# A change to a kernel

A Trainium2 kernel in Tile. Each change is traced through the code before it is run; then its result is given, and at the end why.

## The inputs

From the reference program:

~~~python
kernel_name = 'mk_decoder_preln_d2_seqx_r8_9a8519'
~~~

The reference program's inputs, by name, type and shape:

~~~text
x: float32 [16, 256, 128]
ctx_1024: float32 [16, 64, 128]
L0_attn_Wq: float32 [128, 1024]
L0_attn_Wk: float32 [128, 1024]
L0_attn_Wv: float32 [128, 1024]
L0_attn_Wo: float32 [1024, 128]
L0_attn_bo: float32 [128]
L0_xattn_W_lin: float32 [256, 128]
L0_xattn_b_lin: float32 [128]
L0_xattn_W_gate: float32 [256, 128]
L0_xattn_b_gate: float32 [128]
L0_ffn_ln_gamma: float32 [128]
L0_ffn_ln_beta: float32 [128]
L0_ffn_router_w: float32 [128, 8]
L0_ffn_gate_up_w: float32 [8, 128, 1024]
L0_ffn_down_w: float32 [8, 512, 128]
L0_ffn_shared_gate_up_w: float32 [128, 256]
L0_ffn_shared_down_w: float32 [128, 128]
L1_attn_qkv_w: float32 [384, 128]
L1_attn_qkv_b: float32 [384]
L1_attn_out_w: float32 [128, 128]
L1_attn_out_b: float32 [128]
L1_xattn_w_q: float32 [128, 128]
L1_xattn_w_kv: float32 [256, 128]
L1_xattn_w_out: float32 [128, 128]
L1_xattn_b_out: float32 [128]
L1_ffn_gate_w: float32 [128, 8]
L1_ffn_wg: float32 [8, 128, 64]
L1_ffn_wu: float32 [8, 128, 64]
L1_ffn_wd: float32 [8, 64, 128]
L1_ffn_sg: float32 [128, 128]
L1_ffn_su: float32 [128, 128]
L1_ffn_sd: float32 [128, 128]
~~~

## The kernel

This version passes the check below. Parts that the changes do not touch are left out, as marked.

~~~python
import math
from contextlib import ExitStack
import concourse.bass as bass
import concourse.tile as tile
from concourse import mybir
from concourse.masks import make_identity
from concourse._compat import with_exitstack
F32 = mybir.dt.float32
I32 = mybir.dt.int32
AF = mybir.ActivationFunctionType
ALU = mybir.AluOpType
AX = mybir.AxisListType
PSUM = bass.MemoryType.PSUM
P = 128
B, N, D = 16, 256, 128
S = 64
T = B * N
CH = 512
NCHUNK = T // CH
TPC = CH // P
H = 16
E = 8
NT = T // P
NTILE = 2 * NT + E - 1
EARLY_C = 6
EARLY = -(-(2 * CH * EARLY_C - E * (P - 1)) // P)
LATE = NTILE - EARLY
# ... lines 28 to 33 stand in the diff
    for i in range(n + max(lags)):
        for stage, lag in zip(stages, lags):
# ... lines 36 to 39 left out
    for piece in background:
        piece()
@with_exitstack
def kernel_body(ctx: ExitStack, tc: tile.TileContext, a: dict, out: bass.AP):
# ... lines 44 to 47 left out
    small = ctx.enter_context(tc.tile_pool(name="small", bufs=4))
    def load(pool, shape, src, tag, queue=None):
        t = pool.tile(list(shape), F32, tag=tag, name=tag)
        (queue or nc.sync).dma_start(t, src)
        return t
    def row_of(src):
        return src.rearrange("(o d) -> o d", o=1).partition_broadcast(P)
# ... lines 55 to 57 left out
    def load_x(c):
        nc.sync.dma_start(
# ... lines 60 to 67 stand in the diff
    nc.vector.memset(ones, 1.0)
    nhalf = const.tile([P, TPC], F32, tag="nhalf", name="nhalf")
# ... lines 70 to 72 left out
    def layernorm_stats(src, tag):
# ... lines 74 to 84 left out
    def normalise(dst, src, tag):
        mv, rstd = layernorm_stats(src, tag)
        for t in range(TPC):
            nc.vector.tensor_scalar(
                dst[:, t, :], src[:, t, :], mv[:, t, 0:1], rstd[:, t : t + 1],
                ALU.subtract, ALU.mult,
            )
# ... lines 92 to 98 stand in the diff
            xn = work.tile([P, TPC, D], F32, tag="xn", name=f"xn_{tag}")
        normalise(xn, x[c], tag)
# ... lines 101 to 107 stand in the diff
            return small.tile(list(shape), F32, tag=f"r{nt}_{what}", name=f"{what}_{tag}", bufs=2)
        def first_max(src, k, dst):
            m = new(f"m{k}", (P, nt))
            nc.vector.tensor_reduce(m, src, AX.X, ALU.max)
            eq = new(f"eq{k}")
            nc.vector.tensor_tensor(eq, src, bc(m), ALU.is_equal)
# ... lines 114 to 120 stand in the diff
            return m, dst
        m1, oh1 = first_max(lg, 1, out1)
        yield None
        rest = new("rest")
        nc.vector.scalar_tensor_tensor(rest, oh1, -BIG, lg, ALU.mult, ALU.add)
        m2, oh2 = first_max(rest, 2, out2)
        dm = new("dm", (P, nt))
        nc.vector.tensor_tensor(dm, m2, m1, ALU.subtract)
        yield oh1, oh2, dm
    def shares(dm, w1, w2, e2):
        nc.scalar.activation(e2, dm, AF.Exp)
        nc.vector.tensor_scalar(w1, e2, 1.0, None, ALU.add)
        nc.vector.reciprocal(w1, w1)
        nc.vector.tensor_tensor(w2, e2, w1, ALU.mult)
    def route(lg, tag):
        oh1, oh2, dm = list(choice(lg, TPC, tag))[-1]
        def new(what):
            return small.tile([P, TPC], F32, tag=f"r_{what}", name=f"{what}_{tag}", bufs=2)
        w1, w2, e2 = new("w1"), new("w2"), new("e2")
# ... lines 140 to 147 left out
    def logits_of(psum_pool, ptag, srcT, rw, tag):
# ... lines 149 to 153 left out
        lg = small.tile([P, TPC, E], F32, tag="r_lg", name=f"lgs_{tag}", bufs=2)
        nc.vector.tensor_copy(lg, pl)
        return lg
    def weights_T(dst, psum_pool, ptag, comb, tag):
        pc = psum_pool.tile([E, CH], F32, tag=ptag, name=f"cT_{tag}")
        for t in range(TPC):
# ... lines 160 to 169 stand in the diff
    with ExitStack() as ph:
        DH = 64
        NPAIR = H // 2
        apool = ph.enter_context(tc.tile_pool(name="w_a0", bufs=1))
        wq = load(apool, [P, H * DH], a["L0_attn_Wq"], "wq", nc.scalar)
        wk = load(apool, [P, H * DH], a["L0_attn_Wk"], "wk", nc.scalar)
        bob = load(apool, [P, D], row_of(a["L0_attn_bo"]), "bob")
# ... lines 177 to 193 left out
        bet = load(wpool, [P, 1], a["L0_ffn_ln_beta"].rearrange("(d o) -> d o", o=1), "bet")
        rw0 = load(wpool, [P, E], a["L0_ffn_router_w"], "rw0")
        sgu0 = load(wpool, [P, 2 * P], a["L0_ffn_shared_gate_up_w"], "sgu0")
        sdn0 = load(wpool, [P, D], a["L0_ffn_shared_down_w"], "sdn0")
        for c in range(2, NCHUNK):
            load_x(c)
# ... lines 200 to 218 stand in the diff
            "dn0",
        )
        strip = apool.tile([P, H, 2 * P], F32, tag="strip", name="strip0")
        def bias_strips():
            disti, dist = strip[:, H - 1, :].bitcast(I32), strip[:, H - 2, :]
            nc.gpsimd.iota(disti, [[-1, 2 * P]], base=P, channel_multiplier=1)
            nc.vector.tensor_copy(dist, disti)
            base = (2.0**8) ** (1.0 / H)
            for h in (*range(H - 2), H - 1, H - 2):
# ... lines 228 to 230 left out
                nc.gpsimd.affine_select(
                    strip[:, h, :], strip[:, h, :], [[-1, 2 * P]], ALU.is_ge, BIG,
                    base=P, channel_multiplier=1,
                )
        xtp = ph.enter_context(tc.tile_pool(name="xt_a0", bufs=2))
        qkvp = ph.enter_context(tc.tile_pool(name="qkv_a0", bufs=2))
        pp = ph.enter_context(tc.tile_pool(name="p_a0", bufs=8))
        ps_s = ph.enter_context(tc.tile_pool(name="ps_s0", bufs=4, space=PSUM))
        ps_m = ph.enter_context(tc.tile_pool(name="ps_m0", bufs=3, space=PSUM))
# ... lines 240 to 242 left out
        def stats(c, t0, what="a0"):
            if t0 == 0:
                lnv[what, c] = small.tile(
                    [P, TPC, 2], F32, tag=f"ln_mv_{what}", name=f"mv_{what}_{c}", bufs=2
                )
            for t in (t0, t0 + 1):
                st = small.tile([P, 6], F32, tag="ln_st0", name=f"st_{what}_{c}_{t}")
                nc.vector.bn_stats(st, x[c][:, t, :])
                nc.vector.bn_aggr(lnv[what, c][:, t, :], st)
        def root(c, what, scale=1.0, shift=LN_EPS):
# ... lines 253 to 257 left out
        def centred(c, what, dst, engine):
            mv, rstd = lnv[what, c], lnv["r", what, c]
            for t in range(TPC):
                engine.tensor_scalar(
                    dst[:, t, :], x[c][:, t, :], mv[:, t, 0:1], rstd[:, t : t + 1],
                    ALU.subtract, ALU.mult,
                )
        def shifted(c, what, dst):
            mv, rstd = lnv[what, c], lnv["r", what, c]
            nb = small.tile([P, TPC], F32, tag="nb", name=f"nb_{what}_{c}", bufs=2)
# ... lines 268 to 274 stand in the diff
            root(c, "a0")
            lnv[c] = work.tile([P, TPC, D], F32, tag="xn", name=f"xn_a0_{c}")
            centred(c, "a0", lnv[c], engine or nc.gpsimd)
        def biased(c):
            nc.gpsimd.tensor_tensor(
                x[c], x[c], bob.unsqueeze(1).to_broadcast([P, TPC, D]), ALU.add
# ... lines 281 to 385 left out
        def values(u):
# ... lines 387 to 389 left out
            for jt, c0 in ((0, 0), (1, P)):
                for h in (2 * pair, 2 * pair + 1):
                    rows = slice((h % 2) * DH, (h % 2 + 1) * DH)
# ... lines 393 to 405 left out
        ctxT = wpool.tile([P, B * S], F32, tag="ctxT", name="ctxT")
        half_of = wpool.tile([P, 2], F32, tag="half_of", name="half_of")
        before = wpool.tile([P, P], F32, tag="before", name="before")
        first = wpool.tile([P, E], F32, tag="first", name="first")
        chosen = fp.tile([P, 2, NT, E], F32, tag="chosen", name="chosen")
        slot = fp.tile([P, 2, NT], F32, tag="slot", name="slot")
        slot_in = fp.tile([P, 2, NT], I32, tag="slot_in", name="slot_in")
# ... lines 413 to 419 stand in the diff
        tab_b = fp.tile([1, 2, LATE], I32, tag="tab_b", name="tab_b")
        puts, tabled, room = [], {}, {"m": ps_m}
        def front_constants():
            nc.gpsimd.affine_select(
                half_of, ones[:, 0:2], [[-S, 2]], ALU.is_ge, 0.0, base=0, channel_multiplier=1
            )
            nc.gpsimd.affine_select(
                half_of, half_of, [[S, 2]], ALU.is_ge, 0.0, base=S - 1, channel_multiplier=-1
            )
            nc.gpsimd.affine_select(
                before, ones[:, 0:P], [[1, P]], ALU.is_ge, 0.0, base=-1, channel_multiplier=-1
            )
            for dst, step, base in ((first, T, 0), (rev, -1, E)):
# ... lines 433 to 445 stand in the diff
                ALU.is_ge, 0.0, base=-1, channel_multiplier=0,
            )
# ... lines 448 to 460 left out
        def front_pieces(c):
            seqs = (2 * c, 2 * c + 1)
            t0 = c * TPC
            g = {}
            def held(what, shape, bufs=1):
                g[what] = fp.tile(list(shape), F32, tag=what, name=f"{what}_{c}", bufs=bufs)
                return g[what]
# ... lines 468 to 528 left out
                nc.vector.tensor_tensor(g["ex"], g["ex"], g.pop("sp"), ALU.mult)
# ... lines 530 to 562 left out
                    x[c], g["xn"], 0.5, x[c], ALU.mult, ALU.add
                )
# ... lines 565 to 571 stand in the diff
                held("xT", (P, CH))
                nc.scalar.activation(g["xT"], g.pop("tp"), AF.Identity, bias=bet, scale=gam)
# ... lines 574 to 578 left out
                    )
            def p_logits():
# ... lines 581 to 587 stand in the diff
            def p_second():
                oh1, oh2, dm = next(g["choice"])
                nc.vector.tensor_copy(gap[:, t0 : t0 + TPC], dm)
# ... lines 591 to 602 left out
            def p_pos():
                ts = slice(t0, t0 + TPC)
                row = held("row", (P, TPC, E))
# ... lines 606 to 608 left out
                for k in range(2):
                    at = held("at", (P, TPC, E), 2)
# ... lines 611 to 684 left out
        def new(what, shape):
            return fp.tile(list(shape), F32, tag=f"t_{what}", name=f"t_{what}")
        def mm_counts(tiles_seen):
            ps = tabled["ps"] = room["m"].tile(
                [P, E], F32, tag="m", name=f"counts_{tiles_seen}"
            )
            nc.tensor.matmul(ps, ones, seen[:, tiles_seen, :], start=True, stop=True)
        def tiles_of(what, less):
            cnt = new("cnt", (P, E))
            nc.vector.tensor_scalar(cnt, tabled.pop("ps"), -float(less), None, ALU.add)
# ... lines 695 to 699 left out
            nc.vector.tensor_reduce(num, big, AX.X, ALU.add)
        def starts_of(what, num):
            sq = new("sq", (P, E, E))
            nc.vector.tensor_tensor(
                sq, num.unsqueeze(1).to_broadcast([P, E, E]), lower, ALU.mult
            )
# ... lines 706 to 711 stand in the diff
            else:
                nc.vector.tensor_tensor(d, done[0:1, :], start[0:1, :], ALU.subtract)
                nc.vector.tensor_scalar(d, d, float(P), None, ALU.mult)
# ... lines 715 to 735 stand in the diff
            return row
        def early_pieces():
            def table():
                tiles_of("num_a", P - 1)
                starts_of("start_a", tabled["num_a"])
            def table2():
                start = tabled["start_a"]
                row = entries(tab_a, EARLY, start, None)
                nc.vector.tensor_copy(tab_a[:, 1, :], row)
                done = tabled["done"] = new("done", (P, E))
# ... lines 746 to 749 left out
        def late_pieces():
            def table():
                tiles_of("num_b", 0)
                left = new("left", (P, E))
                nc.vector.tensor_tensor(left, tabled["num_b"], tabled["done"], ALU.subtract)
                starts_of("start_b", left)
                tabled["left"] = left
            def table2():
                row = entries(tab_b, LATE, tabled["start_b"], tabled["done"])
# ... lines 759 to 811 stand in the diff
        with tc.manual_schedule(engines=ordered):
            for t0 in (0, 2):
                stats(0, t0)
            normed(0, nc.vector)
# ... lines 816 to 826 left out
            side = {}
            def plan(first, pieces):
                for k, piece in enumerate(pieces):
                    side.setdefault(first + k, []).append(piece)
# ... lines 831 to 839 left out
            for i in range(steps):
# ... lines 841 to 894 left out
                if at(1):
                    exponentials(at(1), 1)
                if at(5):
# ... lines 898 to 909 stand in the diff
            return (tab_a, i) if i < EARLY else (tab_b, i - EARLY)
        def fetch(i):
            tab, k = entry(i)
            r = nc.values_load(
# ... lines 914 to 920 stand in the diff
            tab, k = entry(i)
# ... lines 922 to 938 stand in the diff
                tab[0:1, 0, k : k + 1], engines=[mybir.EngineType.PE], min_val=0, max_val=E - 1
            )
            state[i]["e"] = e
            xT, gu = state[i].pop("xT"), state[i].pop("gu")
            for what, pool, lo in (("g", ps_g, 0), ("u", ps_u, F0)):
                ps = state[i][what] = pool.tile(
# ... lines 945 to 958 left out
        def down(i):
            s = state[i]
            ps = s["y"] = ps_m.tile([P, D], F32, tag="m", name=f"y0_{i}")
            for f in range(NF0):
                nc.tensor.matmul(
                    ps, s["hT"][:, f, :],
                    dn0[:, bass.ds(s["e"], 1), f, :].rearrange("p e d -> p (e d)"),
# ... lines 966 to 974 stand in the diff
                weights(i)
            for i in range(AHEAD):
# ... lines 977 to 979 left out
            for i in range(NTILE + 2):
# ... lines 981 to 992 left out
                if 0 <= i - 2 < NTILE:
                    down(i - 2)
                if i + 1 < NTILE:
                    turned(i + 1)
                if i < NTILE:
                    gated(i)
# ... lines 999 to 1135 stand in the diff
                st = small.tile([P, 6], F32, tag="ln_st0", name=f"st_a1_{b}_{t}")
                nc.vector.bn_stats(st, x[b // 2][:, b % 2 * 2 + t, :])
                nc.vector.bn_aggr(lnv[b][:, t, :], st)
        def normed(b, engine=None):
            mv = lnv.pop(b)
            ve = small.tile([P, 2], F32, tag="ln_ve1", name=f"ve_a1_{b}", bufs=2)
            nc.gpsimd.tensor_scalar(ve, mv[:, :, 1], LN_EPS, None, ALU.add)
            rstd = small.tile([P, 2], F32, tag="ln_rstd1", name=f"rstd_a1_{b}", bufs=2)
            nc.gpsimd.tensor_tensor(rstd, ve, nhalf[:, 0:2], ALU.pow)
            xn = lnv[b] = xtp.tile([P, 2, D], F32, tag="xn1", name=f"xn_a1_{b}")
            xs = x[b // 2][:, tiles_of(b), :]
            for t in range(2):
                (engine or nc.gpsimd).tensor_scalar(
                    xn[:, t, :], xs[:, t, :], mv[:, t, 0:1], rstd[:, t : t + 1],
# ... lines 1150 to 1156 stand in the diff
            xn = lnv.pop(b)
            for t in range(2):
                nc.tensor.transpose(ps[:, t * P : (t + 1) * P], xn[:, t, :], ident)
        def turned(b):
            xnT[b] = xtp.tile([P, N], F32, tag="xnT", name=f"xnT1_{b}")
            nc.scalar.copy(xnT[b], m_of.pop(("x", b)))
# ... lines 1163 to 1175 left out
        def qk_out(b, which, g0):
            ps = m_of.pop(("qk", b, which, g0))
            for u in range(2):
                dst = qk[b][which][:, g0 + u, :]
# ... lines 1180 to 1212 left out
                on[b] = qkvp.tile([P, 2, H, DH1], F32, tag="on", name=f"on1_{b}")
# ... lines 1214 to 1221 left out
            ps = m_of["on", b] = ps_m.tile([P, 2, P], F32, tag="m", name=f"onT1_{b}")
# ... lines 1223 to 1233 left out
        def y_out(b):
            xs = x[b // 2][:, (b % 2) * 2 : (b % 2) * 2 + 2, :]
# ... lines 1236 to 1238 left out
        def scores(u):
# ... lines 1240 to 1243 left out
            for it in range(2):
                for h, g, r in heads_of(s4):
                    rows = slice(r * 32, (r + 1) * 32)
# ... lines 1247 to 1250 left out
        def greatest(u, i):
            b, h = u[0], heads_of(u[1])[i][0]
            ps = ps_of.pop((b, h))
            pr = pr_of[b, h] = pp.tile([P, 2, N], F32, tag="pr", name=f"p1_{b}_{h}")
            nm = nm_of[b, h] = small.tile([P, 2], F32, tag="nm1", name=f"nm1_{b}_{h}", bufs=8)
# ... lines 1256 to 1262 stand in the diff
        def exponentials(u, i):
            b, h = u[0], heads_of(u[1])[i][0]
            pr, nm = pr_of[b, h], nm_of.pop((b, h))
            for it in range(2):
                nc.scalar.activation(
                    pr[:, it, :], pr[:, it, :], AF.Exp, bias=nm[:, it : it + 1], scale=-1.0
# ... lines 1269 to 1294 left out
        def values_out(u):
            b, s4 = u
            if s4 == 0:
                oa[b] = qkvp.tile([P, NQ, N], F32, tag="oa", name=f"oa1_{b}")
            nc.scalar.copy(oa[b][:, s4, :], o_of.pop((b, s4)))
        ordered = {
# ... lines 1301 to 1329 stand in the diff
                "pS pT0 dG0 pT1 dT0 dG1 pM0 aE0 aT1 aM0 dG3 pM1 dM0 dG2 dM1 pV aM1 pT2 pT3 aE1 aE2"
                " dT2 aT3 aV pM2 dM2 aM2 aE3 dX"
            )
            units = [(b, s4) for b in range(B) for s4 in range(NQ)]
            n = len(units)
            for i in range(n + 6):
                b, p = divmod(i, NQ)
                nxt, last = b + 1, b - 1
                def at(lag):
# ... lines 1339 to 1361 left out
                def piece(k, part):
# ... lines 1363 to 1368 left out
                parts = {
# ... lines 1370 to 1375 left out
                    "dM": lambda k: piece(k, 1),
                    "dX": lambda k: [what(b2) for what, b2 in ahead.get(i, [])],
                    "aE": lambda k: lagged(0, exponentials, k),
                    "aT": lambda k: lagged(1, flipped, k, nc.scalar.copy),
                    "aV": lambda k: lagged(2, values_out),
                    "aM": lambda k: piece(k, 2),
# ... lines 1382 to 1387 stand in the diff
        prp = ph.enter_context(tc.tile_pool(name="pr_l1", bufs=6))
        ptp = ph.enter_context(tc.tile_pool(name="pt_l1", bufs=2))
        hbp = ph.enter_context(tc.tile_pool(name="hb_l1", bufs=2))
        lnp = ph.enter_context(tc.tile_pool(name="ln_l1", bufs=4))
        ps_s = ph.enter_context(tc.tile_pool(name="ps_sl1", bufs=1, space=PSUM))
        ps_m = ph.enter_context(tc.tile_pool(name="ps_ml1", bufs=2, space=PSUM))
# ... lines 1394 to 1396 left out
        held = {}
# ... lines 1398 to 1400 left out
        def stats(what, c, half):
            if ("mv", what, c) not in held:
                held["mv", what, c] = lnp.tile(
                    [P, TPC, 2], F32, tag=f"mv_{what}", name=f"mv_{what}_{c}"
                )
            for t in (2 * half, 2 * half + 1):
                st = small.tile([P, 6], F32, tag="ln_st0", name=f"st_{what}_{c}_{t}")
                nc.vector.bn_stats(st, x[c][:, t, :])
                nc.vector.bn_aggr(held["mv", what, c][:, t, :], st)
# ... lines 1410 to 1417 left out
                nb = held["nb", c] = lnp.tile([P, TPC], F32, tag="nb", name=f"nb_{c}")
# ... lines 1419 to 1472 left out
            t = xtp.tile([P, H, S // 2], F32, tag="half", name=f"half_{u}")
# ... lines 1474 to 1480 left out
            nc.vector.tensor_reduce(sm, held.pop(("half", u))[:, :, 0 : S // 4], AX.X, ALU.add)
# ... lines 1482 to 1563 left out
            nc.vector.tensor_copy(lg, held.pop(("lg", c)))
# ... lines 1565 to 1675 left out
        PLAN = (
# ... lines 1677 to 1685 left out
        plan = [part.split(":") for part in PLAN.split()]
# ... lines 1687 to 1693 left out
_AS_THEY_ARE = [
# ... lines 1695 to 1705 left out
    got = {n: np.ascontiguousarray(inputs[n]) for n in _AS_THEY_ARE}
# ... lines 1707 to 1711 left out
    bias = np.asarray(inputs["L1_attn_qkv_b"]).reshape(16, 3, 8)
    w = [w[:, i].reshape(128, 128).T for i in range(3)]
    bias = [bias[:, i].reshape(1, 128) for i in range(3)]
# ... lines 1715 to 1740 left out
~~~

## The check

Each version is built for the chip and then run in the instruction-level simulator with its race detector on. The run must end, and the outputs must be finite and agree with the reference within bounds. A version can fail by a data race, a semaphore race, a deadlock, NaN or inf, wrong values, a read of memory that it has not written, or a refusal by the build. The simulator fills memory that was never written with NaN and refuses most reads of bytes that still belong to an earlier tile. Tile gives a tile its slot at its first write; tiles of one tag take their slots in the order in which the code first writes them, while other ready work may be reordered; a deadlock over slots is found when the kernel is built.

## Change 1, to the kernel above

~~~diff
--- before.py
+++ after.py
@@ -28,6 +28,8 @@
 ROWS = E * T + (E - 1) * P
 LN_EPS = 1e-5
 BIG = 1e30
+W = D + 2
+DUMP = 2 * T
 def pipelined(units, stages, lags, background=()):
     background = list(background)
     n = len(units)
@@ -60,8 +62,8 @@
             x[c], x_rows[c * CH : (c + 1) * CH, :].rearrange("(t p) d -> p t d", p=P)
         )
     load_x(0)
-    rows_in = tc.dram_tile([ROWS, D], F32, name="rows_in")
-    rows_out = tc.dram_tile([NTILE * P, D], F32, name="rows_out")
+    rows_in = tc.dram_tile([ROWS, W], F32, name="rows_in")
+    rows_out = tc.dram_tile([DUMP + 2 * P * NTILE, D], F32, name="rows_out")
     ident = const.tile([P, P], F32, tag="ident", name="ident")
     make_identity(nc, ident)
     ones = const.tile([P, P], F32, tag="ones", name="ones")
@@ -92,7 +94,7 @@
     def transposed(psum_pool, ptag, src, tag):
         ps = psum_pool.tile([P, CH], F32, tag=ptag, name=f"tp_{tag}")
         for t in range(TPC):
-            nc.tensor.transpose(ps[:, t * P : (t + 1) * P], src[:, t, :], ident)
+            nc.tensor.transpose(ps[:, t * P : (t + 1) * P], src[:, t, 0:D], ident)
         return ps
     def normed_T(dst, psum_pool, ptag, c, tag, xn=None):
         if xn is None:
@@ -101,7 +103,7 @@
         nc.scalar.copy(dst, transposed(psum_pool, ptag, xn, tag))
     wpool = ctx.enter_context(tc.tile_pool(name="w_rest", bufs=1))
     rev = const.tile([P, E], F32, tag="rev", name="rev")
-    def choice(lg, nt, tag, out1=None, out2=None):
+    def choice(lg, nt, tag, out1=None, out2=None, best=None):
         def bc(t):
             return t.unsqueeze(2).to_broadcast([P, nt, E])
         def new(what, shape=(P, nt, E)):
@@ -114,7 +116,7 @@
             nc.vector.tensor_tensor(
                 eq, eq, rev.unsqueeze(1).to_broadcast([P, nt, E]), ALU.mult
             )
-            mi = new(f"mi{k}", (P, nt))
+            mi = new(f"mi{k}", (P, nt)) if k == 2 or best is None else best
             nc.vector.tensor_reduce(mi, eq, AX.X, ALU.max)
             dst = eq if dst is None else dst
             nc.vector.tensor_tensor(dst, eq, bc(mi), ALU.is_equal)
@@ -160,10 +162,9 @@
             nc.tensor.transpose(pc[:, t * P : (t + 1) * P], comb[:, t, :], ident)
         nc.vector.tensor_copy(dst, pc)
     slots = ctx.enter_context(tc.tile_pool(name="slots", bufs=1))
-    slot_out = slots.tile([P, 2, NT], I32, tag="slot_out", name="slot_out")
     weight = slots.tile([P, 2, NT], F32, tag="weight", name="weight")
     moe0 = ExitStack()
-    fp = moe0.enter_context(tc.tile_pool(name="front", bufs=1))
+    fp = moe0.enter_context(tc.tile_pool(name="front", bufs=1, side="right"))
     F0 = 512
     NF0 = F0 // P
     w0pool = moe0.enter_context(tc.tile_pool(name="w_f0", bufs=1, side="right"))
@@ -200,19 +201,20 @@
         wqk1 = load(wpool, [P, 2, 4, P], a["L1_attn_wqk"], "wqk1")
         wv1 = load(wpool, [P, D], a["L1_attn_wv"], "wv1")
         bqk1 = load(wpool, [P, 8], a["L1_attn_bqk"].rearrange("o w g p -> p (o w g)"), "bqk1")
-        bv1 = load(wpool, [1, D], a["L1_attn_bv"], "bv1")
         wo1 = wpool.tile([P, D], F32, tag="wo1", name="wo1")
         for s4 in range(4):
             for g in range(4):
                 at, h = (s4 * 4 + g) * 8, 4 * g + (g + s4) % 4
                 nc.sync.dma_start(wo1[at : at + 8, :], a["L1_attn_wo"][h * 8 : h * 8 + 8, :])
-        bo1 = load(wpool, [1, D], a["L1_attn_out_b"].rearrange("(o d) -> o d", o=1), "bo1")
-        zero = apool.tile([P, 2 * P], F32, tag="zero", name="zero")
+        zero = apool.tile([P, 2, W], F32, tag="zero", name="zero")
         nc.gpsimd.memset(zero, 0.0)
+        dump = apool.tile([P, 2], I32, tag="dump", name="dump")
+        nc.gpsimd.iota(dump, [[1, 2]], base=DUMP, channel_multiplier=2)
+        nc.gpsimd.tensor_copy(zero[:, :, D], dump)
         for r in range(0, ROWS, 2 * P):
             n = min(2 * P, ROWS - r)
             nc.sync.dma_start(
-                rows_in[r : r + n, :].rearrange("(p r) d -> p (r d)", p=P), zero[:, 0:n]
+                rows_in[r : r + n, :].rearrange("(p r) d -> p r d", p=P), zero[:, 0 : n // P, :]
             )
         dn0 = load(
             w0pool, [P, E, NF0, D], a["L0_ffn_down_w"].rearrange("e (c p) d -> p e c d", p=P),
@@ -268,7 +270,7 @@
             nc.vector.scalar_tensor_tensor(nb, mv[:, :, 0], -1.0, rstd, ALU.mult, ALU.mult)
             for t in range(TPC):
                 nc.scalar.activation(
-                    dst[:, t, :], x[c][:, t, :], AF.Identity, bias=nb[:, t : t + 1],
+                    dst[:, t, 0:D], x[c][:, t, :], AF.Identity, bias=nb[:, t : t + 1],
                     scale=rstd[:, t : t + 1],
                 )
         def normed(c, engine=None):
@@ -413,7 +415,9 @@
         seen = fp.tile([P, NT + 1, E], F32, tag="seen", name="seen")
         gap = fp.tile([P, NT], F32, tag="gap", name="gap")
         full = fp.tile([P, E, T // P], F32, tag="full", name="full")
-        tiles = fp.tile([1, EARLY, E], F32, tag="tiles", name="tiles")
+        tiles = fp.tile([P, EARLY, E], F32, tag="tiles", name="tiles")
+        twice = fp.tile([P, NT], F32, tag="twice", name="twice")
+        etab = fp.tile([P, NTILE], F32, tag="etab", name="etab")
         spare = fp.tile([1, LATE], F32, tag="spare", name="spare")
         lower = fp.tile([P, E, E], F32, tag="lower", name="lower")
         tab_a = fp.tile([1, 2, EARLY], I32, tag="tab_a", name="tab_a")
@@ -433,13 +437,14 @@
                 ti = small.tile([P, E], I32, tag="ints", name="ints")
                 nc.gpsimd.iota(ti, [[step, E]], base=base, channel_multiplier=0)
                 nc.gpsimd.tensor_copy(dst, ti)
-            for dst, pattern, base in (
-                (full, [[0, E], [P, T // P]], 0),
-                (tiles, [[1, EARLY], [0, E]], 0),
-                (spare, [[P, LATE]], E * T - (T * 2 // P - EARLY) * P),
+            for dst, pattern, base, each in (
+                (full, [[0, E], [P, T // P]], 0, 0),
+                (tiles, [[1, EARLY], [0, E]], 0, 0),
+                (twice, [[2 * P, NT]], 0, 2),
+                (spare, [[P, LATE]], E * T - (T * 2 // P - EARLY) * P, 0),
             ):
                 ti = fp.tile(list(dst.shape), I32, tag="ints", name="ints")
-                nc.gpsimd.iota(ti, pattern, base=base, channel_multiplier=0)
+                nc.gpsimd.iota(ti, pattern, base=base, channel_multiplier=each)
                 nc.gpsimd.tensor_copy(dst, ti)
             nc.gpsimd.affine_select(
                 lower, ones[:, 0 : E * E].rearrange("p (a b) -> p a b", a=E), [[1, E], [-1, E]],
@@ -565,7 +570,8 @@
             def p_root2():
                 root(c, "f0", 1.0 + LN_EPS, LN_EPS * LN_EPS)
             def p_centred2():
-                shifted(c, "f0", held("xn2", (P, TPC, D), 2))
+                shifted(c, "f0", held("xn2", (P, TPC, W), 2))
+                nc.vector.tensor_copy(g["xn2"][:, :, D], twice[:, t0 : t0 + TPC])
             def mm_turn2():
                 g["tp"] = transposed(room["m"], "m", g["xn2"], f"f0_{c}")
             def p_turned2():
@@ -581,7 +587,8 @@
                 nc.vector.tensor_copy(held("lg", (P, TPC, E)), g.pop("pl"))
                 ts = slice(t0, t0 + TPC)
                 g["choice"] = choice(
-                    g["lg"], TPC, f"f0_{c}", chosen[:, 0, ts, :], chosen[:, 1, ts, :]
+                    g["lg"], TPC, f"f0_{c}", chosen[:, 0, ts, :], chosen[:, 1, ts, :],
+                    g["xn2"][:, :, D + 1],
                 )
             def p_first():
                 next(g["choice"])
@@ -706,6 +713,7 @@
             start = tabled[what] = new(what, (P, E))
             nc.vector.tensor_reduce(start, sq, AX.X, ALU.add)
         def entries(tab, n, start, done):
+            at = slice(0, EARLY) if done is None else slice(EARLY, NTILE)
             d = new("d", (1, E))
             if done is None:
                 nc.vector.tensor_scalar(d, start[0:1, :], -float(P), None, ALU.mult)
@@ -715,21 +723,22 @@
             dd = new("dd", (1, E))
             nc.vector.tensor_copy(dd[:, 0:1], d[:, 0:1])
             nc.vector.tensor_tensor(dd[:, 1:E], d[:, 1:E], d[:, 0 : E - 1], ALU.subtract)
-            ge = new("ge", (1, EARLY, E))[:, 0:n, :]
+            ge = new("ge", (P, EARLY, E))[:, 0:n, :]
             nc.vector.tensor_tensor(
-                ge, tiles[:, 0:n, :], start[0:1, :].unsqueeze(1).to_broadcast([1, n, E]),
-                ALU.is_ge,
-            )
-            ex = new("ex", (1, EARLY))[:, 0:n]
+                ge, tiles[:, 0:n, :], start.unsqueeze(1).to_broadcast([P, n, E]), ALU.is_ge
+            )
+            ex = new("ex", (P, EARLY))[:, 0:n]
             nc.vector.tensor_reduce(ex, ge, AX.X, ALU.add)
+            nc.vector.tensor_scalar(etab[:, at], ex, -1.0, float(E + 1), ALU.mult, ALU.add)
             nc.vector.tensor_scalar(ex, ex, -1.0, None, ALU.add)
+            ge, ex = ge[0:1], ex[0:1]
             nc.vector.tensor_tensor(
                 ge, ge, dd.unsqueeze(1).to_broadcast([1, n, E]), ALU.mult
             )
             row = new("row", (1, EARLY))[:, 0:n]
             nc.vector.tensor_reduce(row, ge, AX.X, ALU.add)
             nc.vector.scalar_tensor_tensor(
-                row, tiles[:, 0:n, 0], float(P), row, ALU.mult, ALU.add
+                row, tiles[0:1, 0:n, 0], float(P), row, ALU.mult, ALU.add
             )
             nc.vector.scalar_tensor_tensor(row, ex, float(T), row, ALU.mult, ALU.add)
             nc.vector.tensor_copy(tab[:, 0, 0:n], ex)
@@ -759,53 +768,14 @@
                 total = new("total2", (1, 1))
                 nc.vector.tensor_reduce(total, tabled["left"][0:1, :], AX.X, ALU.add)
                 live = new("live", (1, LATE))
-                nc.vector.tensor_scalar(live, tiles[:, 0:LATE, 0], total, None, ALU.is_lt)
+                nc.vector.tensor_scalar(live, tiles[0:1, 0:LATE, 0], total, None, ALU.is_lt)
                 nc.vector.tensor_tensor(row, row, spare, ALU.subtract)
                 nc.vector.tensor_tensor(row, row, live, ALU.mult)
                 nc.vector.tensor_tensor(tab_b[:, 1, :], row, spare, ALU.add)
-            def moves():
-                late = tabled["late"] = new("late", (P, E))
-                done = tabled["done"]
-                nc.vector.tensor_tensor(late, tabled["start_b"], done, ALU.subtract)
-                nc.vector.tensor_scalar(
-                    late, late, float(EARLY), float(P), ALU.add, ALU.mult
-                )
-                gain = tabled["gain"] = new("gain", (P, E))
-                nc.vector.scalar_tensor_tensor(
-                    gain, tabled["start_a"], float(P), late, ALU.mult, ALU.subtract
-                )
-                nc.vector.tensor_tensor(late, late, first, ALU.subtract)
-                edge = tabled["edge"] = new("edge", (P, E))
-                nc.vector.scalar_tensor_tensor(
-                    edge, done, float(P), first, ALU.mult, ALU.add
-                )
-            def token(k, what):
-                prod = new("prod", (P, NT, E))
-                nc.vector.tensor_tensor(
-                    prod, chosen[:, k, :, :],
-                    tabled[what].unsqueeze(1).to_broadcast([P, NT, E]), ALU.mult,
-                )
-                got = new(f"of_{what}", (P, NT))
-                nc.vector.tensor_reduce(got, prod, AX.X, ALU.add)
-                return got
-            def result(k, part):
-                at = slot[:, k, :]
-                if part == 0:
-                    edge = token(k, "edge")
-                    nc.vector.tensor_tensor(edge, at, edge, ALU.is_lt)
-                    tabled["is"] = edge
-                elif part == 1:
-                    gain = token(k, "gain")
-                    nc.vector.tensor_tensor(gain, gain, tabled["is"], ALU.mult)
-                    nc.vector.tensor_tensor(at, at, gain, ALU.add)
-                else:
-                    late = token(k, "late")
-                    nc.vector.tensor_tensor(at, at, late, ALU.add)
-                    nc.vector.tensor_copy(slot_out[:, k, :], at)
-            return [
-                (lambda: mm_counts(NT), table), (None, table2), (None, moves),
-                *[(None, lambda k=k, q=q: result(k, q)) for k in range(2) for q in range(3)],
-            ]
+            def both():
+                e2 = new("e2", (P, NT))
+                shares(gap, weight[:, 1, :], weight[:, 0, :], e2)
+            return [(lambda: mm_counts(NT), table), (None, table2), (None, both)]
         ordered = {
             mybir.EngineType.PE, mybir.EngineType.DVE, mybir.EngineType.Activation
         }
@@ -898,12 +868,107 @@
                     values_out(at(5))
                 for _, post in more:
                     post()
+    lpool = ctx.enter_context(tc.tile_pool(name="w_late", bufs=1))
+    DH1 = D // H
+    wq_u = lpool.tile([P, D], F32, tag="wq_u", name="wq_u")
+    wk_u = lpool.tile([P, D], F32, tag="wk_u", name="wk_u")
+    for dst, src in ((wk_u, "L1_xattn_wk"), (wq_u, "L1_xattn_wq")):
+        for g in range(4):
+            nc.sync.dma_start(
+                dst[:, g * 32 : (g + 1) * 32].rearrange("p (r d) -> p r d", r=4),
+                a[src][:, g, :].rearrange("p (r k) -> p r k", r=4)[:, :, 0:DH1],
+            )
+    wvx = load(lpool, [P, D], a["L1_xattn_wv"], "wvx")
+    wox = load(lpool, [P, D], a["L1_xattn_wo"], "wox")
+    boxb = load(lpool, [P, D], row_of(a["L1_xattn_b_out"]), "boxb")
+    I1 = 64
+    rw1 = load(lpool, [P, E], a["L1_ffn_gate_w"], "rw1")
+    wg1 = load(lpool, [P, E, I1], a["L1_ffn_wg"].rearrange("e h i -> h e i"), "wg1")
+    wu1 = load(lpool, [P, E, I1], a["L1_ffn_wu"].rearrange("e h i -> h e i"), "wu1")
+    wd1 = load(
+        lpool, [P, E // 2, D],
+        a["L1_ffn_wd"].rearrange("e i h -> (e i) h").rearrange("(c p) h -> p c h", p=P),
+        "wd1",
+    )
+    sg1 = load(lpool, [P, P], a["L1_ffn_sg"], "sg1")
+    su1 = load(lpool, [P, P], a["L1_ffn_su"], "su1")
+    sd1 = load(lpool, [P, D], a["L1_ffn_sd"], "sd1")
+    kT = lpool.tile([P, B * S], F32, tag="kT", name="kTx")
+    vbd = lpool.tile([P, B, H // 2, 32], F32, tag="vbd", name="vbd")
+    nc.gpsimd.memset(vbd, 0.0)
+    hmask = lpool.tile([P, H], F32, tag="hmask", name="hmask")
+    nc.gpsimd.memset(hmask, 1.0)
+    nc.gpsimd.affine_select(
+        hmask, hmask, [[-DH1, H]], ALU.is_ge, 0.0, base=0, channel_multiplier=1
+    )
+    nc.gpsimd.affine_select(
+        hmask, hmask, [[DH1, H]], ALU.is_ge, 0.0, base=DH1 - 1, channel_multiplier=-1
+    )
+    rmask = lpool.tile([P, 4], F32, tag="rmask", name="rmask")
+    def late_constants(psum_pool, ptag):
+        nc.vector.tensor_reduce(
+            rmask, hmask.rearrange("p (g r) -> p r g", g=4), AX.X, ALU.max
+        )
+        ps = psum_pool.tile([P, D], F32, tag=ptag, name="pmean")
+        nc.tensor.matmul(ps, ones, wq_u, start=True, stop=True)
+        nc.vector.scalar_tensor_tensor(wq_u, ps, -1.0 / D, wq_u, ALU.mult, ALU.add)
+        for half in range(2):
+            cols = slice(half * 512, (half + 1) * 512)
+            ps = psum_pool.tile([P, 512], F32, tag=ptag, name=f"pkx_{half}")
+            nc.tensor.matmul(ps, wk_u, ctxT[:, cols], start=True, stop=True)
+            nc.scalar.copy(kT[:, cols], ps)
+        yield
+        for b4 in range(0, B, 4):
+            ps = psum_pool.tile([P, 4, 4, 2, 2, DH1], F32, tag=ptag, name=f"pvx_{b4}")
+            for k in range(4):
+                b = b4 + k
+                for u in range(2):
+                    nc.tensor.matmul(
+                        ps[u * S : (u + 1) * S, k].rearrange("p g m u d -> p (g m u d)"),
+                        ctxT[:, b * S : (b + 1) * S], wvx, start=True, stop=True,
+                    )
+            vb = vbd[:, b4 : b4 + 4, :, :].rearrange("p b (g m) c -> p b g m c", m=2)
+            for u in range(2):
+                for m in range(2):
+                    c0 = 2 * DH1 * m + DH1 * u
+                    rows = slice(u * S, (u + 1) * S)
+                    nc.vector.tensor_copy(
+                        vb[rows, :, :, m, c0 : c0 + DH1], ps[rows, :, :, m, u, :]
+                    )
+            yield
+    a1c = ExitStack()
+    cp = a1c.enter_context(tc.tile_pool(name="c_a1", bufs=1))
+    strip1 = cp.tile([P, H, 3 * P], F32, tag="strip", name="strip1")
+    disti = cp.tile([P, 3 * P], I32, tag="disti", name="disti1")
+    nc.gpsimd.iota(disti, [[-1, 3 * P]], base=P, channel_multiplier=1)
+    dist = cp.tile([P, 3 * P], F32, tag="dist", name="dist1")
+    ndist = cp.tile([P, 3 * P], F32, tag="ndist", name="ndist1")
+    vpad = []
+    for i in range(2):
+        vp = cp.tile([P, 2, H, 32], F32, tag=f"vpad{i}", name=f"vpad{i}")
+        nc.gpsimd.memset(vp, 0.0)
+        nc.gpsimd.memset(vp[:, :, :, DH1], 1.0)
+        vpad.append(vp)
+    bvb = load(cp, [P, D], row_of(a["L1_attn_bv"].rearrange("o d -> (o d)")), "bvb")
+    bob1 = load(cp, [P, D], row_of(a["L1_attn_out_b"]), "bob1")
+    qscale = -1.0 / math.sqrt(DH1)
+    bqs = cp.tile([P, 4], F32, tag="bqs", name="bqs1")
+    def strip_pieces():
+        def distances():
+            nc.vector.tensor_copy(dist, disti)
+            nc.vector.tensor_scalar(ndist, dist, -1.0, None, ALU.mult)
+            nc.vector.tensor_tensor(dist, dist, ndist, ALU.max)
+            nc.vector.tensor_scalar(bqs, bqk1[:, 0:4], qscale, None, ALU.mult)
+        def slopes(h0):
+            for h in (h0, h0 + 1):
+                nc.vector.tensor_scalar(strip1[:, h, :], dist, 0.5**h, None, ALU.mult)
+        return [distances, *[lambda h=h: slopes(h) for h in range(0, H, 2)]]
     with ExitStack() as ph:
         wk3 = ph.enter_context(tc.tile_pool(name="wk_f0", bufs=3))
         ps_g = ph.enter_context(tc.tile_pool(name="ps_gf0", bufs=2, space=PSUM))
         ps_u = ph.enter_context(tc.tile_pool(name="ps_uf0", bufs=2, space=PSUM))
         ps_m = ph.enter_context(tc.tile_pool(name="ps_mf0", bufs=4, space=PSUM))
-        state = {}
+        state, stores = {}, []
         room["m"] = ps_m
         AHEAD = 8
         def entry(i):
@@ -914,7 +979,7 @@
                 tab[0:1, 1, k : k + 1], engines=[mybir.EngineType.SP], min_val=0,
                 max_val=ROWS - P,
             )
-            xr = fp.tile([P, D], F32, tag="xr", name=f"xr_{i}", bufs=AHEAD)
+            xr = wk3.tile([P, W], F32, tag="xr", name=f"xr_{i}", bufs=AHEAD)
             nc.sync.dma_start(xr, rows_in[bass.ds(r, P), :])
             state.setdefault(i, {})["xr"] = xr
         def weights(i):
@@ -922,17 +987,27 @@
             e = nc.values_load(
                 tab[0:1, 0, k : k + 1], engines=[mybir.EngineType.SP], min_val=0, max_val=E - 1
             )
-            gu = w0pool.tile([P, 2 * F0], F32, tag="gu", name=f"gu_{i}", bufs=AHEAD - 1)
+            gu = wk3.tile([P, 2 * F0], F32, tag="gu", name=f"gu_{i}", bufs=AHEAD - 1)
             nc.sync.dma_start(
                 gu, a["L0_ffn_gate_up_w"][bass.ds(e, 1)].rearrange("e d f -> d (e f)")
             )
             state.setdefault(i, {})["gu"] = gu
         def turn(i):
             ps = state[i]["xp"] = ps_m.tile([P, P], F32, tag="m", name=f"xTr_{i}")
-            nc.tensor.transpose(ps, state[i].pop("xr"), ident)
+            nc.tensor.transpose(ps, state[i]["xr"][:, 0:D], ident)
         def turned(i):
             xT = state[i]["xT"] = wk3.tile([P, P], F32, tag="xTr", name=f"xTs_{i}")
             nc.scalar.activation(xT, state[i].pop("xp"), AF.Identity, bias=bet, scale=gam)
+        def targets(i):
+            xr = state[i].pop("xr")
+            at = wk3.tile([P, 1], F32, tag="at", name=f"at_{i}")
+            nc.vector.tensor_scalar(
+                at, xr[:, D + 1 : W], etab[:, i : i + 1], xr[:, D : D + 1], ALU.is_equal, ALU.add
+            )
+            off = wk3.tile([P, 1], F32, tag="off", name=f"off_{i}")
+            nc.vector.tensor_scalar(off, at, float(DUMP), 2.0 * P * i, ALU.is_ge, ALU.mult)
+            state[i]["to"] = wk3.tile([P, 1], I32, tag="to", name=f"to_{i}", bufs=6)
+            nc.vector.tensor_tensor(state[i]["to"], at, off, ALU.add)
         def hidden(i):
             tab, k = entry(i)
             e = nc.values_load(
@@ -966,9 +1041,21 @@
                     start=(f == 0), stop=(f == NF0 - 1),
                 )
         def store(i):
-            yr = wk3.tile([P, D], F32, tag="yr", name=f"yr_{i}", bufs=4)
-            nc.vector.tensor_copy(yr, state.pop(i)["y"])
-            nc.sync.dma_start(rows_out[i * P : (i + 1) * P, :], yr)
+            s = state.pop(i)
+            yr = wk3.tile([P, D], F32, tag="yr", name=f"yr_{i}", bufs=6)
+            nc.vector.tensor_copy(yr, s["y"])
+            put = nc.gpsimd.indirect_dma_start(
+                out=rows_out, out_offset=bass.IndirectOffsetOnAxis(s["to"][:, 0:1], 0),
+                in_=yr, in_offset=None,
+            )
+            for other in stores:
+                tc.declare_no_dep(
+                    put.ins, other.ins,
+                    reason="a token's results have rows of their own, and those of no token are"
+                    " not read",
+                )
+            stores.append(put)
+        plan(steps + EARLY + 4, [(None, piece) for piece in strip_pieces()])
         assert 16 * (NCHUNK - 1) + 22 + 28 - steps < EARLY - AHEAD and max(side) - steps < NTILE
         with tc.manual_schedule(engines=ordered | {mybir.EngineType.SP}):
             for i in range(AHEAD - 1):
@@ -999,137 +1086,42 @@
                 for _, post in more:
                     post()
                 if i < NTILE:
+                    targets(i)
                     product(i)
                 if 0 <= i - 2 < NTILE:
                     store(i - 2)
-        e2 = wk3.tile([P, NT], F32, tag="e2", name="e2", bufs=1)
-        shares(gap, weight[:, 0, :], weight[:, 1, :], e2)
     moe0.close()
-    yp = ctx.enter_context(tc.tile_pool(name="y_f0", bufs=8))
-    lpool = ctx.enter_context(tc.tile_pool(name="w_late", bufs=1))
-    wqx = load(lpool, [P, 4, P], a["L1_xattn_wq"], "wqx")
-    wkx = load(lpool, [P, 4, P], a["L1_xattn_wk"], "wkx")
-    wvx = load(lpool, [P, D], a["L1_xattn_wv"], "wvx")
-    wox = load(lpool, [P, D], a["L1_xattn_wo"], "wox")
-    boxb = load(lpool, [P, D], row_of(a["L1_xattn_b_out"]), "boxb")
-    I1 = 64
-    rw1 = load(lpool, [P, E], a["L1_ffn_gate_w"], "rw1")
-    wg1 = load(lpool, [P, E, I1], a["L1_ffn_wg"].rearrange("e h i -> h e i"), "wg1")
-    wu1 = load(lpool, [P, E, I1], a["L1_ffn_wu"].rearrange("e h i -> h e i"), "wu1")
-    wd1 = load(
-        lpool, [P, E // 2, D],
-        a["L1_ffn_wd"].rearrange("e i h -> (e i) h").rearrange("(c p) h -> p c h", p=P),
-        "wd1",
-    )
-    sg1 = load(lpool, [P, P], a["L1_ffn_sg"], "sg1")
-    su1 = load(lpool, [P, P], a["L1_ffn_su"], "su1")
-    sd1 = load(lpool, [P, D], a["L1_ffn_sd"], "sd1")
-    DH1 = D // H
-    kT = lpool.tile([P, B * S], F32, tag="kT", name="kTx")
-    vbd = lpool.tile([P, B, H // 2, 32], F32, tag="vbd", name="vbd")
-    nc.gpsimd.memset(vbd, 0.0)
-    hmask = lpool.tile([P, H], F32, tag="hmask", name="hmask")
-    nc.gpsimd.memset(hmask, 1.0)
-    nc.gpsimd.affine_select(
-        hmask, hmask, [[-DH1, H]], ALU.is_ge, 0.0, base=0, channel_multiplier=1
-    )
-    nc.gpsimd.affine_select(
-        hmask, hmask, [[DH1, H]], ALU.is_ge, 0.0, base=DH1 - 1, channel_multiplier=-1
-    )
-    rmask = lpool.tile([P, 4], F32, tag="rmask", name="rmask")
-    wq_u = lpool.tile([P, D], F32, tag="wq_u", name="wq_u")
-    wk_u = lpool.tile([P, D], F32, tag="wk_u", name="wk_u")
-    def late_constants(psum_pool, ptag):
-        for dst, src in ((wk_u, wkx), (wq_u, wqx)):
-            nc.vector.tensor_copy(
-                dst.rearrange("p (g r d) -> p g r d", g=4, r=4),
-                src.rearrange("p g (r k) -> p g r k", r=4)[:, :, :, 0:DH1],
-            )
-        nc.vector.tensor_reduce(
-            rmask, hmask.rearrange("p (g r) -> p r g", g=4), AX.X, ALU.max
+    yp = ctx.enter_context(tc.tile_pool(name="y_f0", bufs=4, side="right"))
+    fetched = {}
+    def gather(b):
+        y2 = fetched[b] = yp.tile([P, 2, 2, D], F32, tag="y2", name=f"y2_{b}")
+        nc.sync.dma_start(
+            y2.rearrange("p t k d -> p t (k d)"),
+            rows_out[2 * N * b : 2 * N * (b + 1), :].rearrange(
+                "(t p k) d -> p t (k d)", t=2, k=2
+            ),
         )
-        ps = psum_pool.tile([P, D], F32, tag=ptag, name="pmean")
-        nc.tensor.matmul(ps, ones, wq_u, start=True, stop=True)
-        nc.vector.scalar_tensor_tensor(wq_u, ps, -1.0 / D, wq_u, ALU.mult, ALU.add)
-        for half in range(2):
-            cols = slice(half * 512, (half + 1) * 512)
-            ps = psum_pool.tile([P, 512], F32, tag=ptag, name=f"pkx_{half}")
-            nc.tensor.matmul(ps, wk_u, ctxT[:, cols], start=True, stop=True)
-            nc.scalar.copy(kT[:, cols], ps)
-        for b4 in range(0, B, 4):
-            ps = psum_pool.tile([P, 4, 4, 2, 2, DH1], F32, tag=ptag, name=f"pvx_{b4}")
-            for k in range(4):
-                b = b4 + k
-                for u in range(2):
-                    nc.tensor.matmul(
-                        ps[u * S : (u + 1) * S, k].rearrange("p g m u d -> p (g m u d)"),
-                        ctxT[:, b * S : (b + 1) * S], wvx, start=True, stop=True,
-                    )
-            vb = vbd[:, b4 : b4 + 4, :, :].rearrange("p b (g m) c -> p b g m c", m=2)
-            for u in range(2):
-                for m in range(2):
-                    c0 = 2 * DH1 * m + DH1 * u
-                    rows = slice(u * S, (u + 1) * S)
-                    nc.vector.tensor_copy(
-                        vb[rows, :, :, m, c0 : c0 + DH1], ps[rows, :, :, m, u, :]
-                    )
-    fetched = {}
-    def gather(c, t):
-        tt = c * TPC + t
-        y2 = fetched[tt] = yp.tile([P, 2, D], F32, tag="y2", name=f"y2_{tt}")
-        for k in range(2):
-            nc.gpsimd.indirect_dma_start(
-                out=y2[:, k, :], out_offset=None, in_=rows_out,
-                in_offset=bass.IndirectOffsetOnAxis(slot_out[:, k, tt : tt + 1], 0),
-            )
-    def collect(c, t):
-        tt = c * TPC + t
-        y2 = fetched.pop(tt)
-        for k in range(2):
-            nc.vector.scalar_tensor_tensor(
-                x[c][:, t, :], y2[:, k, :], weight[:, k, tt : tt + 1], x[c][:, t, :],
-                ALU.mult, ALU.add,
-            )
+    def collect(b):
+        y2 = fetched.pop(b)
+        for t in range(2):
+            tt = 2 * b + t
+            xt = x[tt // TPC][:, tt % TPC, :]
+            for k in range(2):
+                nc.vector.scalar_tensor_tensor(
+                    xt, y2[:, t, k, :], weight[:, k, tt : tt + 1], xt, ALU.mult, ALU.add
+                )
     with ExitStack() as ph:
         NQ = H // 4
-        cp = ph.enter_context(tc.tile_pool(name="c_a1", bufs=1))
         xtp = ph.enter_context(tc.tile_pool(name="xt_a1", bufs=2))
         qkvp = ph.enter_context(tc.tile_pool(name="qkv_a1", bufs=2))
         pp = ph.enter_context(tc.tile_pool(name="p_a1", bufs=8))
         ps_s = ph.enter_context(tc.tile_pool(name="ps_s1", bufs=4, space=PSUM))
         ps_m = ph.enter_context(tc.tile_pool(name="ps_m1", bufs=3, space=PSUM))
         ps_o = ph.enter_context(tc.tile_pool(name="ps_o1", bufs=1, space=PSUM))
-        strip = cp.tile([P, H, 3 * P], F32, tag="strip", name="strip1")
-        disti = cp.tile([P, 3 * P], I32, tag="disti", name="disti1")
-        nc.gpsimd.iota(disti, [[-1, 3 * P]], base=P, channel_multiplier=1)
-        dist = cp.tile([P, 3 * P], F32, tag="dist", name="dist1")
-        ndist = cp.tile([P, 3 * P], F32, tag="ndist", name="ndist1")
-        nc.vector.tensor_copy(dist, disti)
-        nc.vector.tensor_scalar(ndist, dist, -1.0, None, ALU.mult)
-        nc.vector.tensor_tensor(dist, dist, ndist, ALU.max)
-        for h in range(H):
-            nc.vector.tensor_scalar(strip[:, h, :], dist, 0.5**h, None, ALU.mult)
-        vpad = []
-        for i in range(2):
-            vp = cp.tile([P, 2, H, 32], F32, tag=f"vpad{i}", name=f"vpad{i}")
-            nc.gpsimd.memset(vp, 0.0)
-            nc.gpsimd.memset(vp[:, :, :, DH1], 1.0)
-            vpad.append(vp)
-        bvb = cp.tile([P, D], F32, tag="bvb", name="bvb1")
-        bob = cp.tile([P, D], F32, tag="bob", name="bob1")
-        qscale = -1.0 / math.sqrt(DH1)
-        bqs = cp.tile([P, 4], F32, tag="bqs", name="bqs1")
-        nc.vector.tensor_scalar(bqs, bqk1[:, 0:4], qscale, None, ALU.mult)
         xnT, qk, oa, on, lnv = {}, {}, {}, {}, {}
         ps_of, pr_of, nm_of, tp_of, pT_of, o_of, m_of = ({} for _ in range(7))
         def tiles_of(b):
             return slice(b % 2 * 2, b % 2 * 2 + 2)
-        def gathered(b):
-            for t in range(2):
-                gather(b // 2, b % 2 * 2 + t)
-        def collected(b):
-            for t in range(2):
-                collect(b // 2, b % 2 * 2 + t)
         def stats(b):
             lnv[b] = small.tile([P, 2, 2], F32, tag="ln_mv1", name=f"mv_a1_{b}", bufs=3)
             for t in range(2):
@@ -1150,7 +1142,7 @@
                     ALU.subtract, ALU.mult,
                 )
             nc.gpsimd.tensor_tensor(
-                xs, xs, bob.unsqueeze(1).to_broadcast([P, 2, D]), ALU.add
+                xs, xs, bob1.unsqueeze(1).to_broadcast([P, 2, D]), ALU.add
             )
         def turn(b):
             ps = m_of["x", b] = ps_m.tile([P, N], F32, tag="m", name=f"tp_a1_{b}")
@@ -1256,7 +1248,7 @@
             for it in range(2):
                 nc.vector.tensor_tensor_reduce(
                     out=pr[:, it, :], in0=ps[:, it, :],
-                    in1=strip[:, h, (1 - it) * P : (1 - it) * P + N],
+                    in1=strip1[:, h, (1 - it) * P : (1 - it) * P + N],
                     scale=1.0, scalar=3e38, op0=ALU.add, op1=ALU.min,
                     accum_out=nm[:, it : it + 1],
                 )
@@ -1301,29 +1293,30 @@
             mybir.EngineType.PE, mybir.EngineType.DVE, mybir.EngineType.Activation
         }
         with tc.manual_schedule(engines=ordered):
-            for dst, src in ((bvb, bv1), (bob, bo1)):
-                pb = ps_m.tile([P, D], F32, tag="m", name="pbias1")
-                nc.tensor.matmul(pb, ones[0:1, 0:P], src, start=True, stop=True)
-                nc.scalar.copy(dst, pb)
-            late_constants(ps_m, "m")
-            gathered(0)
-            collected(0)
+            consts = late_constants(ps_m, "m")
+            for b in range(3):
+                gather(b)
+            for _ in range(4):
+                next(consts)
+            collect(0)
             stats(0)
+            collect(1)
             normed(0, nc.vector)
-            gathered(1)
+            stats(1)
             turn(0)
             turned(0)
+            list(consts)
             for g0 in (0, 2):
                 for which in range(2):
                     qk_mm(0, which, g0)
                     qk_out(0, which, g0)
+            normed(1, nc.vector)
             v_mm(0)
             v_out(0)
-            gathered(2)
-            ahead = {0: [(collected, 1), (stats, 1), (lambda b: normed(b, nc.vector), 1)]}
+            ahead = {}
             for b in range(2, B):
-                for what, lead in ((gathered, 8), (collected, 5), (stats, 4), (normed, 3)):
-                    if what is not gathered or b > 2:
+                for what, lead in ((gather, 10), (collect, 5), (stats, 4), (normed, 3)):
+                    if what is not gather or b > 2:
                         step = 4 * b - 4 - lead
                         ahead.setdefault(max(1, step), []).append((what, b))
             ORDER = (
@@ -1382,6 +1375,7 @@
                 }
                 for part in ORDER.split():
                     parts[part[:2]](int(part[2:] or 0))
+    a1c.close()
     with ExitStack() as ph:
         xtp = ph.enter_context(tc.tile_pool(name="xt_l1", bufs=2))
         ftp = ph.enter_context(tc.tile_pool(name="ft_l1", bufs=3))
~~~

### Trace

1. Hunks in order.
 - `W = 130`, `DUMP = 8192`; `rows_in` gains two columns, `rows_out` becomes `[DUMP + 256 * NTILE, D]`.
 - `transposed` reads `0:D`; `choice` takes `best`; `slot_out` goes; `fp` moves to the right side.
 - `bv1` and `bo1` go; `zero` is `[P, 2, W]` with `dump` in column D.
 - `shifted` writes `0:D`; `tiles` gets 128 partitions; `twice` and `etab` are new; the `iota` loop gains `each`.
 - `xn2` is W wide; `entries` fills `etab`; `moves`, `token`, `result` give way to `both`.
 - `lpool`, `cp` and `strip1` open before the expert phase; `late_constants` becomes a generator.
 - `xr` and `gu` move to `wk3`; `targets` is added; `store` scatters.
 - `gather` and `collect` work per sequence; `bob1` and `strip1` are renamed; the attention prologue changes.

2. Does each token row carry its own destination? `twice` uses pattern `[[2 * P, NT]]`, base 0, multiplier 2, so tile t, partition p holds 2(128t+p). It runs from 0 to 8190. `p_centred2` copies four columns into column D of `xn2`. Column D+1 is written by the `tensor_reduce` into `best`. `rev` is 8-e, so `best` is 8-e1. Both are DVE writes into SBUF. The scatter into `rows_in` is in lines left out; it needs positions computed from the choice, so it comes after both writes.

3. Is the comparison right? In `entries`, `ex` counts starts at or below the tile, which is e+1. `etab = -ex + 9`, or 8-e. It is written before `ex` is lowered by 1. Equality gives 1 for the first choice and 0 for the second. The first choice therefore lands in row 2·token+1. `shares(gap, weight[:, 1, :], weight[:, 0, :], e2)` puts the first share in k=1. `collect` pairs `y2[:, t, k, :]` with `weight[:, k, tt]`, which agrees.

4. Do all 128 partitions of `etab` hold data? `counts` comes from a matmul with `ones`, hence replicated. `start` is `(P, E)`, and `tiles` is now filled over 128 partitions by `iota` and `tensor_copy`. `ge` and `ex` are full, then cut to `[0:1]` for the table arithmetic with `dd`. The late consumer was changed to `tiles[0:1, 0:LATE, 0]`, matching `live`. Nothing remains with mismatched shapes.

5. Padding rows. `dump[p, r] = 8192+2p+r`; a 256-row block at r0 gives row r0+2p+r that number. ROWS is 32768+896 = 33664 = 131·256+128, so the last block has n=128, one row per partition, values 8192+2p. `zero[:, 0 : n // P, :]` matches `p r d` both times. In `targets`, column D+1 is 0 and `etab` is 1 to 8, so no bit is added. `off` is 256i when `at >= 8192`. Real rows stop at 8191. For i=0 the dump is 8192 to 8447; i=35 gives 17152 to 17407; i=70 ends at 8192+255+17920 = 26367, and the tensor has 8192+71·256 = 26368 rows. In bounds, and exact in fp32.

6. Can one scatter name a row twice? EARLY is ceil(5128/128) = 41 and LATE 30. `spare` is 32768+128(j-23); j=29 starts at 33536, which is precisely the last block. Dead tiles begin at j=23 or later, since at least 64 tiles are live. Region starts and steps are multiples of 128, so no tile mixes block kinds. Indices within one DMA are unique, as the Trainium skill's DMA page asks.

7. Are the `declare_no_dep` pairs truly disjoint? Dump rows differ by tile number. Each real row belongs to one (token, choice), held in one expert tile. The 41 early tiles are full ones, since 6144-8·127 rows always lie in full tiles, and `done` carries the late tiles past them. The pairs do not overlap. Only store-to-store edges are removed. Rows 0 to 8191 are all written, since every token has two choices.

8. Lifetimes. `turn` no longer pops `xr`; `targets(i)` pops it in trip i. With 8 slots, `xr_8` waits for `targets(0)`, and that reads `xr_0` and `etab`, both independent of the later fetch. `gu` has the same kind of wait with 7 slots. `to` has 6 slots and is live from trip i to the store at i+2; `at` and `off` die in their trip. `s["to"]` is read from the popped state in `store(i-2)`, after `targets` filled it. For i=70 the store runs at trip 72, inside `NTILE + 2` = 73. No cycle appears.

9. Removed work: does any reader of `slot_out`, `wqx`, `wkx`, `bv1`, `bo1` survive? The old gather, `late_constants` copies and the bias matmuls go with them. `bvb` and `bob1` are broadcast DMAs from 128-element inputs. `wq_u` and `wk_u` receive the same 8 of 32 columns per head, now by DMA. `wq_u` is loaded before `pmean`.

10. Generator count: one yield after kT and four in `b4`, five in all. Four `next` calls and `list(consts)` complete it. `strip_pieces` has 9 pieces, at trips 45 to 53 of the expert loop, below 71; all heads 0 to 15 are covered before `greatest`. `both` follows the late tables, when the last `gap` column exists.

11. Pools. Left: `lpool`, `a1c`, then `wk3`; right: `fp`, `w0pool`. `ph` closes before `moe0`, and `a1c` closes after attention, so each side stays a stack. Added on the left are about 38 KiB for `cp` (`strip1` 24576 bytes, `vpad` 8192) and about 31 KiB for `lpool` (`vbd` 16384). The `gu` slots only move. The total with `fp` rests on lines left out and cannot be formed.

12. Prologue of attention. `gather(0..2)` fills three of four `y2` slots; `gather(3)` is at step 1, `gather(4)` at 2 with `collect(0)` past, `gather(5)` at 6. `collect(2)` is at 3, `stats(2)` at 4, `normed(2)` at 5. The two `xn1` slots: `xn1_0` is freed by `turn(0)`, written before `normed(1)`. The gathered view `(t p k) d` has 512 rows, t=2, k=2, matching 2·token+k.

13. Weighing. No fault follows from the printed lines. The riskiest access is the scatter with stores declared independent; `off` with 256i and the unique 2·token+bit close it. The residue is SBUF space during the expert phase and the unseen scatter of `xn2`. The forecast is that it passes.

Verdict before the run: it passes the check (chance of passing: 77 in 100).

### Result

The version passed the check.

## Why change 1 passed

A near version failed with a data race:

~~~text
RaceCondition: Single-core race (core 0)
WRITE(rows_out_79) without proper synchronization with prior op WRITE(rows_out_79) that updates DMASW4_49 to 256, but this WRITE only waited on DMASW4_49 >= 240. Both are SDMA packets (numbered per (queue, engine) ring, over the whole run, in the order their producers registered them): prior is packet #124 on SWDGE queue 0 (qPoolDynamic) engine 12; current is packet #125 on SWDGE queue 0 (qPoolDynamic) engine 12: same ring (engine 12), but no packet from #124 up to (not including) #125 carries DMB or WB, and a bit on the later packet itself orders nothing before it. Remedy: DMB or WB on the ea [cut]
[cut]
~~~

From that version to this one:

~~~diff
--- before.py
+++ after.py
@@ -64,5 +64,5 @@
     load_x(0)
     rows_in = tc.dram_tile([ROWS, W], F32, name="rows_in")
-    rows_out = tc.dram_tile([DUMP + 2 * P, D], F32, name="rows_out")
+    rows_out = tc.dram_tile([DUMP + 2 * P * NTILE, D], F32, name="rows_out")
     ident = const.tile([P, P], F32, tag="ident", name="ident")
     make_identity(nc, ident)
@@ -1005,6 +1005,8 @@
                 at, xr[:, D + 1 : W], etab[:, i : i + 1], xr[:, D : D + 1], ALU.is_equal, ALU.add
             )
+            off = wk3.tile([P, 1], F32, tag="off", name=f"off_{i}")
+            nc.vector.tensor_scalar(off, at, float(DUMP), 2.0 * P * i, ALU.is_ge, ALU.mult)
             state[i]["to"] = wk3.tile([P, 1], I32, tag="to", name=f"to_{i}", bufs=6)
-            nc.vector.tensor_copy(state[i]["to"], at)
+            nc.vector.tensor_tensor(state[i]["to"], at, off, ALU.add)
         def hidden(i):
             tab, k = entry(i)
~~~

The place most likely to break is `store(i)`. Each scatter into `rows_out` is declared free of dependence on every earlier one by `tc.declare_no_dep`, so a row that two stores name can be an unordered write.

Real rows are `2 * token` plus the choice bit, 0 to 8191, each named once. Padding rows all carry numbers 8192 to 8447 from `zero[:, :, D]`, repeated from one 256-row block of `rows_in` to the next (a tile of 128 rows spans half a block; the last block, of 128 rows, has the even numbers only). The line that separates them is `nc.vector.tensor_scalar(off, at, float(DUMP), 2.0 * P * i, ALU.is_ge, ALU.mult)`, which adds 256i to padding only. Tile 70 ends at 8447 + 17920 = 26367, and `DUMP + 2 * P * NTILE` gives 26368 rows.

The near version lacks `off` and has `DUMP + 2 * P` rows, so padding of different tiles lands on the same 256 rows. Its message reports two writes of `rows_out_79`, the later waiting only for `DMASW4_49 >= 240` where 256 was due, on one SWDGE ring with no barrier. The message names no tiles or rows; since each token row is named once, only padding rows can be shared by two stores.

The rule comes from the message and agrees with the Trainium skill's DMA page: a shared queue or engine does not order two DMAs that write the same row. Dump rows are never read, so harm on a chip is doubtful there (not run).

The trace in hindsight. Steps 5 and 7 decided it: 256i keeps the tiles' dump ranges apart, and the token rows are unique.

Step 12 is false: "`collect(2)` is at 3, `stats(2)` at 4, `normed(2)` at 5". With `step = 4 * b - 4 - lead` and `max(1, step)`, all three for b=2 are at step 1; 3, 4 and 5 belong to b=3. The slot conclusion survives, since `collect(0)` and `collect(1)` precede the loop.

Step 11 says "about 31 KiB for `lpool`"; the printed tiles add to 30832 bytes, 30.1 KiB. Its total could not be formed from printed lines; the pass settles that the build found space. Step 2 left the `rows_in` scatter to omitted lines; the pass clears it in the simulator. Step 10's trips 45 to 53 assume the omitted `side` lookup.

To carry over. When a change declares scattered stores independent, list every row each store can name, padding rows included, and check that no two stores share one, even where nothing reads the row.
